# A change to a kernel

A Trainium2 kernel in raw Bass. Each change is traced through the code before it is run; then its result is given, and at the end why.

## The inputs

The reference program's inputs, by name, type and shape:

~~~text
L0_attn_x: float32 [1, 2048, 128]
L0_attn_w_qkv: float32 [128, 384]
L0_attn_w_o: float32 [128, 128]
L0_attn_log_scale: float32 [16]
L0_ffn_w1: float32 [512, 128]
L0_ffn_b1: float32 [512]
L0_ffn_w2: float32 [128, 512]
L0_ffn_b2: float32 [128]
L1_attn_W_q: float32 [128, 128]
L1_attn_W_k: float32 [128, 128]
L1_attn_W_v: float32 [128, 128]
L1_attn_W_o: float32 [128, 128]
L1_ffn_w_gate: int32 [384, 128]
L1_ffn_w_up: int32 [384, 128]
L1_ffn_w_down: int32 [128, 384]
~~~

## The kernel

This version passes the check below. Parts that the changes do not touch are left out, as marked.

~~~python
from contextlib import ExitStack
import numpy as np
import concourse.bass as bass
from concourse import mybir
FP32, BF16, I32 = mybir.dt.float32, mybir.dt.bfloat16, mybir.dt.int32
ALU = mybir.AluOpType
ACT = mybir.ActivationFunctionType
AX = mybir.AxisListType
P = 128
T, D = 2048, 128
H, DH = 16, 8
NT = T // P
BLK = 512
TPB = BLK // P
NB = T // BLK
TPU = 2
NU = NT // TPU
HG = 4
NG = H // HG
ROWS = 64
MROW = 48
VW = 32
# ... lines 23 to 25 left out
SCALE = float(DH) ** -0.5
NEG = -1e30
FIRST = [sum(TPB * (q + 1) for q in range(b)) for b in range(NB + 1)]
STEPS = FIRST[NB]
LEAD = 20
LAG = 2
NSLOT = 16
S_BANKS, E_BANKS, O_BANK, X_BANK = 0, 4, 6, 7
TURNING = (4, 5, 7)
def block_of(step):
    return max(b for b in range(NB) if FIRST[b] <= step)
def rope_frequencies():
    gamma = np.asarray((14.134725142, 21.022039639, 25.01085758, 30.424876126), np.float32)
    inv0 = np.float32(1.0) / (gamma / gamma[0])
    inv1 = np.float32(10000.0) ** (np.float32(-2.0) * np.arange(DH // 2, dtype=np.float32) / np.float32(DH))
# ... lines 41 to 44 left out
class Chain:
    def __init__(self, eng, sem):
        self.eng, self.sem, self.n = eng, sem, 0
# ... lines 48 to 51 left out
    def mark(self, ins):
        self.n += 1
        ins.then_inc(self.sem, 1)
        return self.n
def build(nc, x_in, w_qkv, w_o0, log_scale, w1, b1, w2, b2, w_q, w_k, w_v, w_o1, w_gate, w_up, w_down, out):
    ctx = ExitStack()
    with ctx:
        def sb(name, shape, dt):
            return ctx.enter_context(nc.sbuf_tensor(name, shape, dt))
        def sem(name):
            return ctx.enter_context(nc.semaphore(name))
        X = sb("x_res", [P, NT, D], FP32)
        XN = sb("x_norm", [P, NT, D], FP32)
        ATT = XN
        VX = sb("v_all", [P, NT, H, DH + 1], FP32)
# ... lines 67 to 69 left out
        K2 = sb("k_group", [P, HG, T], BF16)
        Q1 = sb("q_group_max", [P, T], BF16)
        K1 = sb("k_group_max", [P, T], BF16)
        VG = sb("v_group", [P, NT, HG, VW], FP32)
        WORK = sb("work", [P, 11264], FP32)
        SIN = sb("sin", [P, 2, NT, H * DH // 2], FP32)
        COS = sb("cos", [P, 2, NT, H * DH // 2], FP32)
        WQKV = sb("w_qkv_sb", [P, 2, 3 * D], FP32)
        WO = sb("w_o_sb", [P, 2, D], FP32)
        W1T = sb("w1_t", [P, HID0], FP32)
        W2T = sb("w2_t", [P, C0, D], FP32)
        WGT = sb("w_gate_t", [P, HID1], FP32)
        WUT = sb("w_up_t", [P, HID1], FP32)
        WDT = sb("w_down_t", [P, C1, D], FP32)
        B1 = sb("b1_sb", [P, C0], FP32)
        B2 = sb("b2_sb", [P, D], FP32)
        IDF = sb("ident_f", [P, P], FP32)
        IDB = sb("ident_b", [P, P], BF16)
        CM = sb("causal_b", [P, P], BF16)
        STAT = sb("ln_stat", [P, NT, 6], FP32)
# ... lines 90 to 97 left out
        MT = sb("neg_max_rows", [HG * 3, 2, BLK], BF16)
        RD = sb("o_recip", [P, TPB, HG], FP32)
        PS = ctx.enter_context(nc.psum_tensor("ps", [P, 8, 512], FP32))
        def bank(n):
            return PS[:, n, :]
        def bank_bf(n):
            return PS[:, n, :].bitcast(BF16)
        def work(at, n):
            return WORK[:, at:at + n]
        PR = WORK[:, 0:NSLOT * BLK].rearrange("p (s n) -> p s n", s=NSLOT)
        OT = work(NSLOT * BLK, BLK)
        XNT = work(9216, T)
        inv0, inv1 = rope_frequencies()
        ld_x = [sem(f"x_loaded{b}") for b in range(NB)]
        ld_qkv, ld_w, ld_b = sem("w_qkv_loaded"), sem("weights_loaded"), sem("biases_loaded")
        ident_ready, scale_ready, zeroed = sem("ident_ready"), sem("scale_ready"), sem("zeroed")
# ... lines 114 to 118 left out
        POSI = sb("positions_i", [P, NT], I32)
        POSF = sb("positions_f", [P, NT], FP32)
        TH0 = sb("angles_unscaled", [P, NT, DH // 2], FP32)
# ... lines 122 to 125 left out
        TURNED = [[WQKV[:, 1, n * P:(n + 1) * P] for n in range(3)] + [WO[:, 1, :]],
                  [W1T[:, n * P:(n + 1) * P] for n in range(C0)], [W2T[:, n, :] for n in range(C0)],
                  *[[w[:, n, :] for n in range(C1)] for w in WI]]
        def load_inputs(sp):
            for b in range(NB):
                sp.dma_start(X[:, TPB * b:TPB * (b + 1), :],
                             x_in[0, BLK * b:BLK * (b + 1), :].rearrange("(i p) d -> p i d", p=P)).then_inc(ld_x[b], 16)
                if b == 0:
                    sp.dma_start(WQKV[:, 0, :], w_qkv).then_inc(ld_qkv, 16)
# ... lines 135 to 137 left out
            for n, w in enumerate((w_gate, w_up)):
                sp.dma_start(WI[n].bitcast(I32), w.rearrange("(c p) d -> p c d", p=P)).then_inc(ld_w, 16)
            sp.dma_start(WI[2].bitcast(I32), w_down.rearrange("p (c n) -> p c n", c=C1)).then_inc(ld_w, 16)
# ... lines 141 to 143 left out
        def load_biases(act):
            act.dma_start(ESC[:, :], log_scale.rearrange("(a n) -> a n", a=1).broadcast_to([P, H])).then_inc(ld_b, 16)
            act.wait_ge(ld_b, 16)
            act.activation(ESC[:, :], ESC[:, :], ACT.Exp).then_inc(scale_ready, 1)
            act.dma_start(B1[:, :], b1.rearrange("(c p) -> p c", p=P), allow_slow_non_contiguous=True).then_inc(ld_b, 16)
            act.dma_start(B2[:, :], b2.rearrange("(a n) -> a n", a=1).broadcast_to([P, D])).then_inc(ld_b, 16)
        def constants(pool):
            pool.iota(POSI[:, :], pattern=[[P, NT]], base=0, channel_multiplier=1).then_inc(pool_chain, 1)
            for m in (IDF, IDB, CM):
                pool.memset(m[:, :], 0.0).then_inc(pool_chain, 1)
            pool.wait_ge(pool_chain, 4)
            for m in (IDF, IDB):
                pool.affine_select(out=m[:, :], in_=m[:, :], compare_op=ALU.not_equal, fill=1.0,
# ... lines 157 to 166 stand in the diff
                link(eng.tensor_copy(POSF[:, :], POSI[:, :]))
            for f in range(DH // 2):
                ins = eng.tensor_scalar(TH0[:, :, f], POSF[:, :], (inv0, inv1)[layer][f], None, ALU.mult)
                last = link.mark(ins)
            eng.wait_ge(link.sem, last)
            th4 = th.rearrange("p (i h f) -> p i h f", i=NT, h=H)
            t0 = TH0[:, :, :].unsqueeze(2).broadcast_to([P, NT, H, DH // 2])
            if layer == 0:
                eng.wait_ge(scale_ready, 1)
                e = ESC[:, :].unsqueeze(1).unsqueeze(3).broadcast_to([P, NT, H, DH // 2])
                link(eng.tensor_tensor(th4, t0, e, ALU.mult))
# ... lines 178 to 182 left out
        def reduce_angles(dve, link, layer):
            th, k = (v[:, layer].rearrange("p i m -> p (i m)") for v in (SIN, COS))
            dve.wait_ge(turns_ready, layer + 1)
            c1 = 6.28125
            c2 = float(np.float32(np.round((2 * np.pi - c1) * 2 ** 21) / 2 ** 21))
            c3 = float(np.float32(2 * np.pi - c1 - c2))
            for c in (c1, c2, c3):
                link(dve.scalar_tensor_tensor(out=th, in0=k, scalar=-c, in1=th, op0=ALU.mult, op1=ALU.add))
            dve.tensor_scalar(th, th, 3.1415925, -3.1415925, ALU.min, ALU.max).then_inc(theta_ready, 1)
# ... lines 192 to 196 left out
        def cosines(eng, link, layer):
            k = COS[:, layer].rearrange("p i m -> p (i m)")
            eng.wait_ge(sin_ready, 2 * layer + 2)
            link(eng.tensor_tensor(k, k, k, ALU.mult))
            eng.tensor_scalar(k, k, -2.0, 1.0, ALU.mult, ALU.add).then_inc(tables, 1)
        def prepare_weights(dve, link):
            dve.wait_ge(ld_w, 16 * 10)
            for w in WI:
                link(dve.tensor_scalar(w, w.bitcast(I32), float(np.float32(1.0 / 127.0)), None, ALU.mult))
            for n, (s, red) in enumerate(((W1T[:, :].rearrange("p (c n) -> p c n", c=C0), P),
# ... lines 207 to 211 left out
                link(dve.tensor_reduce(al, s, AX.X, ALU.add, apply_absolute_value=True))
# ... lines 213 to 220 left out
        def turn_weights(pe, n):
# ... lines 222 to 224 left out
            if n >= 4:
                pe.wait_ge(w_kept, n - 3)
            for c, src in enumerate(TURNED[n]):
                last = pe.transpose(PS[:, n % 4, c * P:(c + 1) * P], src, IDF[:, :])
            last.then_inc(w_turned, 1)
        def keep_weights(dve, n):
            dve.wait_ge(w_turned, n + 1)
            if n == 0:
                dve.tensor_copy(WQKV[:, 1, :], PS[:, 0, 0:3 * D])
                dve.tensor_copy(WO[:, 1, :], PS[:, 0, 3 * D:4 * D]).then_inc(w_kept, 1)
            else:
# ... lines 236 to 262 stand in the diff
            return last
        def attention(layer):
            L = f"l{layer}_"
            p1_loaded = [sem(f"{L}max_operands{b}") for b in range(NB)]
            p2_loaded = [sem(f"{L}operands{b}") for b in range(NB)]
            m_written = [sem(f"{L}max_rows{b}") for b in range(NB)]
            v_loaded = sem(L + "v_group")
            s_full, s_read = sem(L + "scores_full"), sem(L + "scores_read")
            nm_ready, nm_chain, mp_ready = sem(L + "neg_max"), sem(L + "split_chain"), sem(L + "max_split")
            m_turned, m_kept = sem(L + "max_turned"), sem(L + "max_kept")
            e_full, e_done, masked = sem(L + "exp_in"), sem(L + "exp_done"), sem(L + "masked")
            pv_done, o_kept, o_turned = sem(L + "pv_done"), sem(L + "o_kept"), sem(L + "o_turned")
            recip, normalised = sem(L + "recip"), sem(L + "normalised")
            normed, turned, kept = sem(L + "normed"), sem(L + "xn_turned"), sem(L + "xn_kept")
            var_ready, root_ready = sem(L + "var"), sem(L + "root")
            qkv_ready, qk_kept, v_kept = sem(L + "qkv_ready"), sem(L + "qk_kept"), sem(L + "v_kept")
            chain, rotated, rest1, rest2 = sem(L + "op_chain"), sem(L + "rotated"), sem(L + "rest1"), sem(L + "rest2")
            high, mid, low, doubled = sem(L + "high"), sem(L + "mid"), sem(L + "low"), sem(L + "doubled")
            edge, stacked, stored = sem(L + "edge"), sem(L + "stacked"), sem(L + "stacks_stored")
            QK = work(0, NU * 512).rearrange("p (u t a n) -> p u t a n", u=NU, t=TPU, a=2)
            ROT = [work(4096 + 512 * n, 512) for n in range(2)]
            tmp = [work(5120 + 256 * n, 256).rearrange("p (a t m) -> p t a m", t=TPU, a=2) for n in range(4)]
# ... lines 285 to 290 stand in the diff
                return ASM[u % 2].rearrange("p a t h c -> p (a t h) c")[:, :, DH * n:DH * (n + 1)]
            def part(u, a, n):
                return ASM[u % 2][:, a].rearrange("p t h c -> p (t h) c")[:, :, DH * n:DH * (n + 1)]
            def words(u, a):
                return ASM[u % 2][:, a].rearrange("p t h c -> p (t h) c").bitcast(I32)\
                    .rearrange("p r (n w) -> p r n w", w=DH // 2)
            BESIDE = {3: range(0, 2), 4: range(2, 4), 5: range(4, 6), 6: range(6, 9), 7: range(9, 12)}
# ... lines 298 to 304 stand in the diff
                b = block_of(t)
                c, q = divmod(t - FIRST[b], TPB)
                return b, c, q, (BLK if c < b else P * (q + 1))
            def exp_step(s):
                b = block_of(s)
                kt = s - FIRST[b]
                return b, kt, P * max(0, kt - TPB * b)
            def beside(g, s, nxt):
                return (g, s + LEAD) if s < LEAD else (nxt, s - LEAD) if nxt is not None else None
            def maxima_ended(g, s, nxt, ago):
                t = s + LEAD - ago
# ... lines 316 to 337 left out
            USES = []
# ... lines 339 to 345 left out
            def max_bank(g, b):
                at = FIRST[b + 1] - 1 - LEAD + M_TURN
                return X_BANK if isinstance(g, int) and g == 0 and at < 0 else turning_bank(at, "max", b)
            def out_bank(b):
                return turning_bank(FIRST[b + 1] - 1 + O_TURN, "out", b)
            def bank_free(g, s, kind, n, prev):
                at = USES.index((s, kind, n)) - len(TURNING)
                while True:
                    if at < 0 and prev is None:
                        return e_done, 0
                    s, kind, n = USES[at % len(USES)]
                    before = 0 if at >= 0 else -1
# ... lines 358 to 367 left out
                    at -= len(TURNING)
            with nc.Block() as block:
                @block.sync
                def _(sp):
                    if layer == 0:
                        load_inputs(sp)
                    def load_max(g, b):
                        cols = slice(BLK * b, BLK * (b + 1))
                        for j in range(HG):
                            rows = slice(ROWS * (j % 2), ROWS * (j % 2) + 32)
# ... lines 378 to 381 left out
                    def load_exp(g, b):
                        cols = slice(BLK * b, BLK * (b + 1))
                        for j in range(2):
                            rows = slice(ROWS * j, ROWS * (j + 1))
                            sp.dma_start(K2[rows, j:HG:2, cols], KA[rows, bass.ds(g * 2, 2), cols]).then_inc(p2_loaded[b], 16)
                        sp.dma_start(Q2[:, :, cols], QA[:, bass.ds(g * 2, 2), cols]).then_inc(p2_loaded[b], 16)
                    def write_max(g, b):
                        wait_for(sp, m_kept, g * NB + (b + 1))
                        wait_for(sp, p2_loaded[b], g * 48 + 48)
                        for j in range(HG):
                            at = ROWS * (j % 2) + MROW
                            sp.dma_start(Q2[at:at + 3, j // 2, BLK * b:BLK * (b + 1)], MT[3 * j:3 * j + 3, b % 2, :])\
                              .then_inc(m_written[b], 16)
# ... lines 395 to 403 stand in the diff
                        for b in range(NB):
                            wait_for(sp, s_full, g * (2 * STEPS) + 2 * (FIRST[NB - 1] + TPB * (b + 1)))
                            load_max(g + 1, b)
                        write_max(g, 3)
                        for b in range(NB):
                            wait_for(sp, e_full, g * (4 * STEPS) + 4 * (FIRST[NB - 1] + TPB * (b + 1)))
                            load_exp(g + 1, b)
                            if b < 2:
                                write_max(g + 1, b)
                    write_max(NG - 1, 2)
                    write_max(NG - 1, 3)
# ... lines 415 to 419 left out
                def _(pe):
                    def maxima(g, t, pairs=(0, 1)):
# ... lines 422 to 424 left out
                        at = P * (TPB * b + q)
                        for pair in pairs:
                            wait_for(pe, s_read, g * (2 * STEPS) + (2 * t + pair - 1))
                            for j in (2 * pair, 2 * pair + 1):
                                rows = slice(32 * j, 32 * j + 32)
                                last = pe.matmul(PS[:, S_BANKS + j, 0:w], Q1[rows, at:at + P],
                                                 K1[rows, BLK * c:BLK * c + w], start=True, stop=(c < b))
                            if c == b:
                                for j in (2 * pair, 2 * pair + 1):
                                    last = pe.matmul(PS[:, S_BANKS + j, w - P:w], IDB[:, :], CM[:, :],
                                                     start=False, stop=True)
                            last.then_inc(s_full, 1)
                    def turn_max(g, b, at=None):
                        wait_for(pe, mp_ready, g * NB + (b + 1))
                        if at is None:
                            wait_for(pe, m_kept, b)
                        else:
                            wait_for(pe, *bank_free(*at))
                        for q in range(TPB):
                            last = pe.transpose(bank_bf(max_bank(g, b))[0:3 * HG, q * P:(q + 1) * P],
                                                MP[:, q, :, :].rearrange("p j n -> p (j n)"), IDB[:, :])
                        last.then_inc(m_turned, 1)
                    def scores(g, s, j, prev):
# ... lines 448 to 452 left out
                        pe.matmul(PS[:, turning_bank(s, "exp", j), 0:BLK - q0], K2[:, j, kt * P:(kt + 1) * P],
                                  Q2[:, j // 2, BLK * b + q0:BLK * (b + 1)], start=True, stop=True).then_inc(e_full, 1)
                    def product(g, s):
# ... lines 456 to 462 left out
                        for j in range(HG):
                            last = pe.matmul(PS[VW * j:VW * (j + 1), O_BANK, q0:BLK], VG[:, kt, j, :],
                                             PR[:, (4 * s + j) % NSLOT, 0:BLK - q0],
                                             start=(kt == 0), stop=(kt == TPB * (b + 1) - 1))
                        last.then_inc(pv_done, 1)
                    def turn_output(g, b, at=None):
                        wait_for(pe, o_kept, g * NB + (b + 1))
                        if at is not None:
                            wait_for(pe, *bank_free(*at))
                        for q in range(TPB):
                            last = pe.transpose(PS[:, out_bank(b), q * P:(q + 1) * P], OT[:, q * P:(q + 1) * P], IDF[:, :])
                        last.then_inc(o_turned, 1)
# ... lines 475 to 478 left out
                    def step(g, s, prev, nxt):
                        at = beside(g, s, nxt)
                        scores(g, s, 0, prev)
                        if at:
                            maxima(*at, (0,))
# ... lines 484 to 489 left out
                        if at:
                            maxima(*at, (1,))
# ... lines 492 to 499 left out
                    def turn(b):
                        pe.wait_ge(normed, b + 1)
                        if b >= 2:
                            pe.wait_ge(kept, b - 1)
                        for t in range(TPB):
                            last = pe.transpose(PS[:, O_BANK + b % 2, t * P:(t + 1) * P], XN[:, TPB * b + t, :], IDF[:, :])
                        last.then_inc(turned, 1)
                    def project(u):
                        pe.wait_ge(kept, u // 2 + 1)
                        if u >= 2:
# ... lines 510 to 522 stand in the diff
                                pe.wait_ge(stored, n - 2)
                            for k in range(4):
                                for t in range(TPU):
                                    h = 8 * (f % 2) + 2 * k
                                    last = pe.transpose(
                                        bank_bf(E_BANKS + n % 3)[:, (TPU * k + t) * P:(TPU * k + t + 1) * P],
                                        ASM[u % 2][:, f // 2, t, h:h + 2, :].rearrange("p h c -> p (h c)"), IDB[:, :])
                            last.then_inc(stacked, 1)
                    pe.wait_ge(ident_ready, 3)
# ... lines 532 to 543 stand in the diff
                    for t in BEHIND:
                        lead(0, t)
                    pe.wait_ge(stored, 4 * NU)
                    pe.wait_ge(m_kept, 2)
                    drive(pe, step)
                    for s in range(STEPS - LAG, STEPS):
                        product(NG - 1, s)
                    pe.wait_ge(normalised, NG * NB - 1)
                    pe.wait_ge(m_kept, NG * NB)
                    turn_output(NG - 1, NB - 1)
                @block.vector
                def _(dve):
                    def reduce(g, t):
# ... lines 557 to 559 left out
                        for pair in range(2):
                            wait_for(dve, s_full, g * (2 * STEPS) + (2 * t + pair + 1))
                            dve.tensor_reduce(MX[:, c, q, 2 * pair:2 * pair + 2],
                                              PS[:, S_BANKS + 2 * pair:S_BANKS + 2 * pair + 2, 0:w], AX.X, ALU.max)\
                               .then_inc(s_read, 1)
                        if t in M_END:
                            wait_for(dve, s_read, g * (2 * STEPS) + 2 * (t + 1))
                            wait_for(dve, mp_ready, g * NB + b)
                            dve.tensor_reduce(NM[:, :], MX[:, 0:b + 1, :, :].rearrange("p c q j -> p (q j) c"),
                                              AX.X, ALU.max, negate=True).then_inc(nm_ready, 1)
                    def keep_max(g, b):
# ... lines 571 to 573 left out
                        dve.tensor_copy(MT[:, b % 2, :], bank_bf(max_bank(g, b))[0:3 * HG, 0:BLK]).then_inc(m_kept, 1)
                    def normalise(g, b):
                        wait_for(dve, o_turned, g * NB + (b + 1))
                        o = bank(out_bank(b)).rearrange("p (q j c) -> p q j c", q=TPB, j=HG)
                        dve.reciprocal(RD[:, :, :], o[:, :, :, DH]).then_inc(recip, 1)
                        wait_for(dve, recip, g * NB + (b + 1))
                        dst = ATT[:, TPB * b:TPB * (b + 1), bass.ds(g * (HG * DH), HG * DH)]
                        dve.tensor_tensor(dst.rearrange("p q (j d) -> p q j d", d=DH), o[:, :, :, 0:DH],
                                          RD[:, :, :].unsqueeze(3).broadcast_to([P, TPB, HG, DH]), ALU.mult)\
# ... lines 583 to 587 left out
                    def step(g, s, prev, nxt):
                        if at := beside(g, s, nxt):
                            reduce(*at)
                        if at := maxima_ended(g, s, nxt, M_TURN):
                            keep_max(*at)
                        if at := block_ended(g, s, prev, O_TURN):
                            normalise(*at)
                        if layer == 0 and isinstance(g, int) and g == NG - 1 and s == PREPARE:
# ... lines 596 to 600 left out
                            reduce_angles(dve, weights, 1)
                    def rotate(u):
                        dve.wait_ge(qk_kept, u + 1)
                        x1, x2 = (QK[:, u].rearrange("p t a (m two) -> p t a m two", two=2)[:, :, :, :, n] for n in (0, 1))
                        y1, y2 = (ROT[u % 2].rearrange("p (a t m two) -> p t a m two", a=2, t=TPU, two=2)[:, :, :, :, n]
                                  for n in (0, 1))
                        cos, sin = (v[:, layer, TPU * u:TPU * (u + 1), :].unsqueeze(2).broadcast_to([P, TPU, 2, D // 2])
                                    for v in (COS, SIN))
                        if u >= 1:
                            dve.wait_ge(rotated, u)
                        dve.tensor_tensor(tmp[0], x1, cos, ALU.mult)
                        dve.tensor_tensor(tmp[1], x2, sin, ALU.mult)
                        dve.tensor_tensor(tmp[2], x1, sin, ALU.mult)
                        link(dve.tensor_tensor(tmp[3], x2, cos, ALU.mult))
# ... lines 615 to 629 stand in the diff
                        dve.wait_ge(high, u + 1)
                        dve.tensor_tensor(rows_of(R1), rows_of(ROT[u % 2]), asm_rows(u, 0), ALU.subtract).then_inc(rest1, 1)
                        if u + 1 < NU:
                            rotate(u + 1)
                        dve.wait_ge(mid, u + 1)
                        if u >= 1:
                            dve.wait_ge(low, u)
                        dve.tensor_tensor(rows_of(R2), rows_of(R1), asm_rows(u, 3), ALU.subtract).then_inc(rest2, 1)
                        for t in BESIDE.get(u - 1, ()):
                            lead(0, t)
                    for t in (*BESIDE[NU - 1], *BEHIND):
# ... lines 641 to 644 left out
                def _(act):
                    def keep_output(g, b):
                        wait_for(act, pv_done, g * STEPS + FIRST[b + 1])
                        wait_for(act, o_turned, g * NB + b)
                        act.activation(OT[:, :], bank(O_BANK), ACT.Copy).then_inc(o_kept, 1)
                    def step(g, s, prev, nxt):
                        b, kt, q0 = exp_step(s)
                        wait_for(act, pv_done, g * STEPS + (s - NSLOT // HG + 1))
                        for j in range(HG):
                            e = 4 * s + j
                            wait_for(act, e_full, g * (4 * STEPS) + (e + 1))
                            act.activation(PR[:, e % NSLOT, 0:BLK - q0], PS[:, turning_bank(s, "exp", j), 0:BLK - q0],
                                           ACT.Exp, scale=SCALE).then_inc(e_done, 1)
                            if j == 1 and (at := block_ended(g, s, prev, O_KEEP)):
# ... lines 659 to 665 stand in the diff
                        act.activation(QK[:, u].rearrange("p t a n -> p t (a n)"), PS[:, banks, 0:2 * D], ACT.Copy)\
                           .then_inc(qk_kept, 1)
                        act.activation(VX[:, TPU * u:TPU * (u + 1), :, 0:DH],
                                       PS[:, banks, 2 * D:3 * D].rearrange("p t (h d) -> p t h d", d=DH), ACT.Copy)\
                           .then_inc(v_kept, 1)
                    def store(n):
                        u, f = divmod(n, 4)
                        act.wait_ge(stacked, n + 1)
                        dst = (QA, KA)[f // 2][:, 4 * (f % 2):4 * (f % 2) + 4, TPU * P * u:TPU * P * (u + 1)].bitcast(I32)
                        act.copy(dst, PS[:, E_BANKS + n % 3, :].bitcast(I32).rearrange("p (s n) -> p s n", s=4))\
# ... lines 676 to 692 stand in the diff
                            act.wait_ge(stacked, 4 * (u - 1))
                        act.activation(asm_rows(u, 0), rows_of(ROT[u % 2]), ACT.Copy).then_inc(high, 1)
                        if u >= 1:
                            store(4 * (u - 1))
                            store(4 * (u - 1) + 1)
                        act.wait_ge(rest1, u + 1)
                        act.activation(asm_rows(u, 3), rows_of(R1), ACT.Copy).then_inc(mid, 1)
# ... lines 700 to 705 stand in the diff
                        act.activation(part(u, 1, 4), rows_of(R2)[:, half:, :], ACT.Copy).then_inc(low, 1)
                    for f in range(4):
                        store(4 * (NU - 1) + f)
                    drive(act, step)
                    keep_output(NG - 1, NB - 1)
                @block.gpsimd
                def _(pool):
                    def load_v(g, b):
                        tiles = slice(TPB * b, TPB * (b + 1))
                        pool.tensor_copy(VG[:, tiles, :, 0:DH + 1], VX[:, tiles, bass.ds(g * HG, HG), :]).then_inc(v_loaded, 1)
                    def split_max(g, b):
# ... lines 717 to 731 left out
                    def step(g, s, prev, nxt):
# ... lines 733 to 738 left out
                            wait_for(pool, pv_done, g * STEPS)
                            load_v(g, NB - 1)
                        if kt >= TPB * b:
                            wait_for(pool, e_done, g * (4 * STEPS) + 4 * (s + 1))
                            v = PR[:, 4 * s % NSLOT:4 * s % NSLOT + HG, 0:P]
                            pool.affine_select(out=v, in_=v, compare_op=ALU.is_ge, fill=0.0, base=0,
                                               pattern=[[0, HG], [1, P]], channel_multiplier=-1).then_inc(masked, 1)
                        if at := maxima_ended(g, s, nxt, 0):
                            split_max(*at)
                    if layer == 0:
                        constants(pool)
# ... lines 750 to 763 stand in the diff
                            v = words(u, a)
                            pool.tensor_copy(v[:, :, to, :], v[:, :, 0:1, :].broadcast_to([P, TPU * H, 2, DH // 2]))
                        pool.wait_ge(mid, u + 1)
                        for a, to in ((0, 2), (1, 1)):
                            v = words(u, a)
                            last = pool.tensor_copy(v[:, :, to, :], v[:, :, 3, :])
                        last.then_inc(doubled, 1)
# ... lines 771 to 777 stand in the diff
                        lead(0, t)
                    drive(pool, step)
        def feed_forward(layer):
            L = f"l{layer}_"
            a_turned, a_kept, projected, added = (sem(L + n) for n in ("att_turned", "att_kept", "projected", "added"))
            normed, turned, kept = sem(L + "ff_normed"), sem(L + "ff_turned"), sem(L + "ff_kept")
            hid_full, hid_done, gate_done = sem(L + "hid_full"), sem(L + "hid_done"), sem(L + "gate_done")
            down, chain, stored = sem(L + "down"), sem(L + "ff_chain"), sem(L + "stored")
            var_ready, root_ready = sem(L + "ff_var"), sem(L + "ff_root")
            nh = (C0, C1)[layer]
            AT = work(0, T)
            HT = [work(2048 + 512 * n, 512) for n in range(2 * nh)]
            GT = [work(6144 + 512 * n, 512) for n in range(2)]
            with nc.Block() as block:
                def wo(pe, b):
# ... lines 793 to 795 left out
                    for t in range(TPB):
                        at = P * (TPB * b + t)
                        last = pe.matmul(PS[:, E_BANKS + b % 2, t * P:(t + 1) * P], AT[:, at:at + P], WO[:, layer, :],
                                         start=True, stop=True)
                    last.then_inc(projected, 1)
                def up(pe, b):
                    pe.wait_ge(kept, b + 1)
                    xs = XNT[:, BLK * b:BLK * (b + 1)]
                    for c in range(nh):
                        for k, w in enumerate((W1T,) if layer == 0 else (WGT, WUT)):
# ... lines 806 to 809 left out
                            pe.matmul(bank(n % 4), w[:, c * P:(c + 1) * P], xs, start=True, stop=True).then_inc(hid_full, 1)
                def back(pe, b):
# ... lines 812 to 816 left out
                    for t in range(TPB):
                        for c in range(nh):
                            last = pe.matmul(PS[:, E_BANKS + b % 2, t * P:(t + 1) * P],
                                             HT[nh * (b % 2) + c][:, t * P:(t + 1) * P], w[:, c, :],
                                             start=(c == 0), stop=(c == nh - 1))
                    last.then_inc(down, 1)
                @block.tensor
                def _(pe):
                    for b in range(NB):
                        if b >= 2:
                            pe.wait_ge(a_kept, b - 1)
                        for t in range(TPB):
                            last = pe.transpose(PS[:, O_BANK + b % 2, t * P:(t + 1) * P], ATT[:, TPB * b + t, :], IDF[:, :])
                        last.then_inc(a_turned, 1)
# ... lines 831 to 833 left out
                    for b in range(NB):
                        pe.wait_ge(normed, b + 1)
                        pe.wait_ge(a_kept, NB)
                        if b >= 2:
                            pe.wait_ge(kept, b - 1)
                        for t in range(TPB):
                            last = pe.transpose(PS[:, O_BANK + b % 2, t * P:(t + 1) * P], XN[:, TPB * b + t, :], IDF[:, :])
                        last.then_inc(turned, 1)
                        up(pe, b)
                        if b >= 1:
                            back(pe, b - 1)
                    back(pe, NB - 1)
                @block.scalar
                def _(act):
                    for b in range(NB):
# ... lines 849 to 855 stand in the diff
                    for b in range(NB):
                        act.wait_ge(turned, b + 1)
                        act.activation(XNT[:, BLK * b:BLK * (b + 1)], bank(O_BANK + b % 2), ACT.Copy).then_inc(kept, 1)
                        for c in range(nh):
                            n = nh * b + c
                            if layer == 0:
                                act.wait_ge(hid_full, n + 1)
                                if b >= 2:
                                    act.wait_ge(down, b - 1)
                                act.activation(HT[nh * (b % 2) + c], bank(n % 4), ACT.Gelu, bias=B1[:, c:c + 1])\
                                   .then_inc(hid_done, 1)
                            else:
# ... lines 868 to 870 left out
                                act.activation(GT[n % 2], bank(2 * n % 4), ACT.Silu).then_inc(gate_done, 1)
                def add(dve, link, b):
                    dve.wait_ge(down, b + 1)
                    x = X[:, TPB * b:TPB * (b + 1), :]
                    o = bank(E_BANKS + b % 2).rearrange("p (t d) -> p t d", t=TPB)
                    if layer == 0:
                        tmp = XN[:, TPB * b:TPB * (b + 1), :]
                        link(dve.tensor_tensor(tmp, o, B2[:, :].unsqueeze(1).broadcast_to([P, TPB, D]), ALU.add))
                        dve.tensor_tensor(x, x, tmp, ALU.add).then_inc(added, 1)
                    else:
                        dve.tensor_tensor(x, x, o, ALU.add).then_inc(added, 1)
                @block.vector
                def _(dve):
                    link = Chain(dve, chain)
                    for b in range(NB):
                        dve.wait_ge(projected, b + 1)
                        x = X[:, TPB * b:TPB * (b + 1), :].rearrange("p t d -> p (t d)")
# ... lines 888 to 897 stand in the diff
                        if layer == 1:
                            for c in range(nh):
                                n = nh * b + c
                                dve.wait_ge(gate_done, n + 1)
                                dve.wait_ge(hid_full, 2 * n + 2)
                                if b >= 2:
                                    dve.wait_ge(down, b - 1)
                                dve.tensor_tensor(HT[nh * (b % 2) + c], GT[n % 2], bank((2 * n + 1) % 4), ALU.mult)\
                                   .then_inc(hid_done, 1)
                            if b >= 1:
                                add(dve, link, b - 1)
# ... lines 909 to 913 left out
                def _(sp):
                    if layer == 1:
                        for b in range(NB):
                            sp.wait_ge(added, NB + b + 1)
                            sp.dma_start(out[0, BLK * b:BLK * (b + 1), :].rearrange("(i p) d -> p i d", p=P),
                                         X[:, TPB * b:TPB * (b + 1), :]).then_inc(stored, 16)
                        sp.wait_ge(stored, 16 * NB)
        for layer in range(2):
# ... lines 922 to 926 left out
def kernel(**inputs):
# ... lines 928 to 937 left out
    args.append(nc.dram_tensor("out_x", (1, T, D), _mybir.dt.float32, kind="ExternalOutput").ap())
# ... lines 939 to 941 left out
~~~

## The check

Each version is built for the chip and then run in the instruction-level simulator with its race detector on. The run must end, and the outputs must be finite and agree with the reference within bounds. A version can fail by a data race, a semaphore race, a deadlock, NaN or inf, wrong values, a read of memory that it has not written, or a refusal by the build. The simulator fills memory that was never written with NaN and refuses most reads of bytes that still belong to an earlier tile.

## Change 1, to the kernel above

~~~diff
--- before.py
+++ after.py
@@ -157,10 +157,6 @@
                                    base=0, pattern=[[-1, P]], channel_multiplier=1).then_inc(ident_ready, 1)
             pool.affine_select(out=CM[:, :], in_=CM[:, :], compare_op=ALU.is_ge, fill=NEG,
                                base=0, pattern=[[-1, P]], channel_multiplier=1).then_inc(ident_ready, 1)
-        def zeros(pool):
-            pool.memset(K2[:, :, :].bitcast(I32), 0).then_inc(zeroed, 1)
-            pool.memset(VG[:, :, :, :], 0.0).then_inc(zeroed, 1)
-            pool.memset(VX[:, :, :, DH:DH + 1], 1.0).then_inc(zeroed, 1)
         def angles(eng, link, layer):
             th, k = (v[:, layer].rearrange("p i m -> p (i m)") for v in (SIN, COS))
             if layer == 0:
@@ -236,27 +232,31 @@
                 dst = (W1T[:, :], W2T[:, :, :].rearrange("p c n -> p (c n)"), WGT[:, :], WUT[:, :],
                        WDT[:, :, :].rearrange("p c n -> p (c n)"))[n - 1]
                 dve.tensor_copy(dst, PS[:, n % 4, 0:dst.shape[1]]).then_inc(w_kept, 1)
-        def row_statistics(dve, link, b, var_ready):
-            ts = slice(TPB * b, TPB * (b + 1))
-            for i in range(TPB * b, TPB * (b + 1)):
-                n = link.mark(dve.bn_stats(STAT[:, i, :], X[:, i, :]))
-            for i in range(TPB * b, TPB * (b + 1)):
-                dve.wait_ge(link.sem, n)
+        def row_statistics(dve, link, blocks, var_ready, loaded=None):
+            ts = slice(TPB * blocks[0], TPB * (blocks[-1] + 1))
+            for b in blocks:
+                if loaded:
+                    dve.wait_ge(loaded[b], 16)
+                for i in range(TPB * b, TPB * (b + 1)):
+                    n = link.mark(dve.bn_stats(STAT[:, i, :], X[:, i, :]))
+            dve.wait_ge(link.sem, n)
+            for i in range(ts.start, ts.stop):
                 m = link.mark(dve.bn_aggr(MV[:, i, :], STAT[:, i, :]))
             dve.wait_ge(link.sem, m)
             dve.tensor_scalar(VAR[:, ts], MV[:, ts, 1], EPS, None, ALU.add).then_inc(var_ready, 1)
-        def root(act, b, var_ready, root_ready):
-            ts = slice(TPB * b, TPB * (b + 1))
-            act.wait_ge(var_ready, b + 1)
+        def root(act, n, blocks, var_ready, root_ready):
+            ts = slice(TPB * blocks[0], TPB * (blocks[-1] + 1))
+            act.wait_ge(var_ready, n)
             act.activation(ROOT[:, ts], VAR[:, ts], ACT.Sqrt).then_inc(root_ready, 1)
-        def normalise_rows(dve, link, b, root_ready):
-            ts = slice(TPB * b, TPB * (b + 1))
-            dve.wait_ge(root_ready, b + 1)
+        def invert_roots(dve, link, n, blocks, root_ready):
+            ts = slice(TPB * blocks[0], TPB * (blocks[-1] + 1))
+            dve.wait_ge(root_ready, n)
             link(dve.reciprocal(RSTD[:, ts], ROOT[:, ts]))
             link(dve.tensor_tensor(ROOT[:, ts], RSTD[:, ts], RSTD[:, ts], ALU.mult))
             link(dve.tensor_tensor(ROOT[:, ts], ROOT[:, ts], VAR[:, ts], ALU.mult))
             link(dve.tensor_scalar(ROOT[:, ts], ROOT[:, ts], -0.5, 1.5, ALU.mult, ALU.add))
             link(dve.tensor_tensor(RSTD[:, ts], RSTD[:, ts], ROOT[:, ts], ALU.mult))
+        def normalise_rows(dve, b):
             for i in range(TPB * b, TPB * (b + 1)):
                 last = dve.tensor_scalar(XN[:, i, :], X[:, i, :], MV[:, i, 0:1], RSTD[:, i:i + 1],
                                          ALU.subtract, ALU.mult)
@@ -285,6 +285,7 @@
             R1, R2 = work(6144, 512), work(6656, 512)
             ASM = [work(7168 + 2048 * n, 2048).bitcast(BF16).rearrange("p (a t h c) -> p a t h c", t=TPU, a=2, h=H)
                    for n in range(2)]
+            XNV = VG[:, :, :, :].rearrange("p i j c -> p (i j c)")
             def rows_of(v):
                 return v.rearrange("p (r d) -> p r d", d=DH)
             def asm_rows(u, n):
@@ -298,7 +299,6 @@
             BEHIND = range(12, LEAD)
             M_END = {FIRST[b + 1] - 1: b for b in range(NB)}
             PREPARE = 28
-            ANGLES_AT = 2
             TURN_WEIGHTS = {30: (0,), 35: (1, 2, 3), 36: (4, 5)}
             M_TURN, O_TURN, O_KEEP = 2, 4, 2
             def max_step(t):
@@ -395,9 +395,10 @@
                     for b in range(NB):
                         sp.wait_ge(stored, 8 * (b + 1))
                         load_max(0, b)
+                        if b == NB - 1:
+                            write_max(0, 0)
                         sp.wait_ge(zeroed, 1)
                         load_exp(0, b)
-                    write_max(0, 0)
                     write_max(0, 1)
                     with sp.Fori(0, NG - 1) as g:
                         write_max(g, 2)
@@ -510,13 +511,13 @@
                             pe.wait_ge(v_kept, u - 1)
                         for t in range(TPU):
                             at = P * (TPU * u + t)
-                            last = pe.matmul(PS[:, TPU * (u % 2) + t, 0:3 * D], XNT[:, at:at + P], WQKV[:, layer, :],
+                            last = pe.matmul(PS[:, TPU * (u % 2) + t, 0:3 * D], XNV[:, at:at + P], WQKV[:, layer, :],
                                              start=True, stop=True)
                         last.then_inc(qkv_ready, 1)
                     def stack(u):
                         pe.wait_ge(low, u + 1)
                         pe.wait_ge(doubled, u + 1)
-                        pe.wait_ge(edge, 2 + 2 * min(u, 1))
+                        pe.wait_ge(edge, min(4, 3 + u))
                         for f in range(4):
                             n = 4 * u + f
                             if n >= 3:
@@ -532,12 +533,14 @@
                     turn(0)
                     turn(1)
                     pe.wait_ge(ld_qkv, 16)
-                    for b in range(NB):
-                        project(2 * b)
-                        project(2 * b + 1)
-                        if b + 2 < NB:
-                            turn(b + 2)
+                    project(0)
+                    project(1)
+                    turn(2)
+                    turn(3)
                     for u in range(NU):
+                        if 2 * u + 3 < NU:
+                            project(2 * u + 2)
+                            project(2 * u + 3)
                         stack(u)
                         for t in BESIDE.get(u, ()):
                             lead(0, t)
@@ -615,15 +618,14 @@
                         dve.tensor_tensor(y1, tmp[0], tmp[1], ALU.subtract)
                         dve.tensor_tensor(y2, tmp[2], tmp[3], ALU.add).then_inc(rotated, 1)
                     link = Chain(dve, chain)
-                    for b in range(NB):
-                        if layer == 0:
-                            if b == ANGLES_AT:
-                                reduce_angles(dve, link, 0)
-                            dve.wait_ge(ld_x[b], 16)
-                        row_statistics(dve, link, b, var_ready)
-                        if b >= 1:
-                            normalise_rows(dve, link, b - 1, root_ready).then_inc(normed, 1)
-                    normalise_rows(dve, link, NB - 1, root_ready).then_inc(normed, 1)
+                    row_statistics(dve, link, range(NB), var_ready, ld_x if layer == 0 else None)
+                    if layer == 0:
+                        reduce_angles(dve, link, 0)
+                    invert_roots(dve, link, 1, range(NB), root_ready)
+                    for b in range(NB):
+                        normalise_rows(dve, b).then_inc(normed, 1)
+                    if layer == 0:
+                        cosines(dve, link, 0)
                     dve.wait_ge(tables, layer + 1)
                     rotate(0)
                     for u in range(NU):
@@ -659,7 +661,7 @@
                                 keep_output(*at)
                     def keep_turned(b):
                         act.wait_ge(turned, b + 1)
-                        act.activation(XNT[:, BLK * b:BLK * (b + 1)], bank(O_BANK + b % 2), ACT.Copy).then_inc(kept, 1)
+                        act.activation(XNV[:, BLK * b:BLK * (b + 1)], bank(O_BANK + b % 2), ACT.Copy).then_inc(kept, 1)
                     def keep_qkv(u):
                         act.wait_ge(qkv_ready, u + 1)
                         banks = slice(TPU * (u % 2), TPU * (u % 2) + TPU)
@@ -676,17 +678,14 @@
                            .then_inc(stored, 1)
                     if layer == 0:
                         load_biases(act)
-                    for b in range(NB):
-                        root(act, b, var_ready, root_ready)
+                    root(act, 1, range(NB), var_ready, root_ready)
                     if layer == 0:
                         sines(act, 0)
                     keep_turned(0)
                     keep_turned(1)
-                    for b in range(NB):
-                        keep_qkv(2 * b)
-                        keep_qkv(2 * b + 1)
-                        if b + 2 < NB:
-                            keep_turned(b + 2)
+                    keep_qkv(0)
+                    keep_qkv(1)
+                    keep_turned(2)
                     for u in range(NU):
                         act.wait_ge(rotated, u + 1)
                         if u >= 2:
@@ -700,6 +699,11 @@
                         if u >= 1:
                             store(4 * (u - 1) + 2)
                             store(4 * (u - 1) + 3)
+                        if u == 0:
+                            keep_turned(3)
+                        if 2 * u + 3 < NU:
+                            keep_qkv(2 * u + 2)
+                            keep_qkv(2 * u + 3)
                         act.wait_ge(rest2, u + 1)
                         half = TPU * H
                         act.activation(part(u, 0, 5), rows_of(R2)[:, 0:half, :], ACT.Copy)
@@ -750,14 +754,14 @@
                         first = Chain(pool, pool_chain)
                         first.n = 4
                         angles(pool, first, 0)
-                        cosines(pool, first, 0)
-                        zeros(pool)
                     for n in range(2):
-                        if n:
-                            pool.wait_ge(qkv_ready, NU)
-                        pool.memset(ASM[n][:, :, :, :, MROW:ROWS], 0.0).then_inc(edge, 1)
-                        pool.wait_ge(edge, 2 * n + 1)
+                        pool.memset(ASM[n].bitcast(I32)[:, :, :, :, MROW // 2:ROWS // 2], 0).then_inc(edge, 1)
+                    for n in range(2):
+                        pool.wait_ge(edge, n + 1)
                         pool.memset(ASM[n][:, 1, :, :, MROW:MROW + 3], 1.0).then_inc(edge, 1)
+                    if layer == 0:
+                        pool.memset(K2[:, :, :].bitcast(I32), 0).then_inc(zeroed, 1)
+                        pool.memset(VX[:, :, :, DH:DH + 1], 1.0).then_inc(zeroed, 1)
                     for u in range(NU):
                         pool.wait_ge(high, u + 1)
                         for a, to in ((0, slice(1, 5, 3)), (1, slice(2, 6, 3))):
@@ -771,7 +775,9 @@
                         for t in BESIDE.get(u - 1, ()):
                             lead(0, t)
                     pool.wait_ge(v_kept, NU)
-                    pool.wait_ge(zeroed, 3)
+                    pool.wait_ge(qkv_ready, NU)
+                    pool.memset(VG[:, :, :, :], 0.0).then_inc(zeroed, 1)
+                    pool.wait_ge(zeroed, 3 + layer)
                     for b in range(NB):
                         load_v(0, b)
                     for t in (*BESIDE[NU - 1], *BEHIND):
@@ -849,7 +855,7 @@
                         act.wait_ge(a_turned, b + 1)
                         act.activation(AT[:, BLK * b:BLK * (b + 1)], bank(O_BANK + b % 2), ACT.Copy).then_inc(a_kept, 1)
                     for b in range(NB):
-                        root(act, b, var_ready, root_ready)
+                        root(act, b + 1, (b,), var_ready, root_ready)
                     if layer == 0:
                         sines(act, 1)
                         act.wait_ge(ld_b, 48)
@@ -888,10 +894,12 @@
                         dve.tensor_tensor(x, x, bank(E_BANKS + b % 2), ALU.add).then_inc(added, 1)
                         dve.wait_ge(added, b + 1)
                         dve.wait_ge(a_turned, b + 1)
-                        row_statistics(dve, link, b, var_ready)
+                        row_statistics(dve, link, (b,), var_ready)
                         if b >= 1:
-                            normalise_rows(dve, link, b - 1, root_ready).then_inc(normed, 1)
-                    normalise_rows(dve, link, NB - 1, root_ready).then_inc(normed, 1)
+                            invert_roots(dve, link, b, (b - 1,), root_ready)
+                            normalise_rows(dve, b - 1).then_inc(normed, 1)
+                    invert_roots(dve, link, NB, (NB - 1,), root_ready)
+                    normalise_rows(dve, NB - 1).then_inc(normed, 1)
                     if layer == 0:
                         cosines(dve, link, 1)
                     for b in range(NB):
~~~

### Trace

1. Hunks in order.
- `zeros` removed: memsets of `K2`, `VG`, `VX`; three increments of `zeroed`.
- `row_statistics`, `root` and new `invert_roots` take block ranges; `var_ready`, `root_ready`, `ld_x`.
- `XNV`, a flat view of `VG`.
- `ANGLES_AT` removed.
- `write_max(0, 0)` moves ahead of `load_exp(0, 3)`.
- `project` reads `XNV`; `stack` waits `edge >= min(4, 3 + u)`.
- TensorE: `project(2..7)` interleaved with `stack`; banks 0-3, 4-6, 6-7.
- VectorE: one statistics pass; `cosines(…, 0)` moves here.
- `keep_turned` writes `XNV`.
- ScalarE: one `root`; `keep_turned(3)` and `keep_qkv(2..7)` move into the `u` loop.
- GpSimd: both `ASM` edge memsets early; `K2` and `VX` memsets follow.
- GpSimd: `VG` memset after `qkv_ready`; wait `3 + layer`.
- `feed_forward`: calls adapted.

2. `XNV`. Size: 16·4·32 = 2048 fp32 per partition, equal to `T`. It is fp32 SBUF, legal as ScalarE output and as matmul operand. Is each column written before it is read? `keep_turned(b)` writes 512b..512b+512. `project(u)` reads 256u..256u+256 after `kept >= u // 2 + 1`: u=0 needs 1, u=3 (768..1024) needs 2, u=7 (1792..2048) needs 4. Every read is covered. No allocation grows.

3. `VG` changes role. Can the memset clobber `XNV` early? `pool.wait_ge(qkv_ready, NU)` needs 8 increments, each attached to the last matmul of a `project`. The Trainium skill, TensorE: Matmul & The Clock Gate, states that matmuls start and end in program order, so all reads are finished. ScalarE's writes precede them through `kept`. Then `load_v` overwrites columns 0:9 of each 32 after `zeroed >= 3 + layer`. Layer 0: `K2` 1, `VX` 2, `VG` 3. Layer 1: only `VG`, giving 4. Both waits need every increment issued so far. Columns 9:32 are zero in both layers.

4. `zeroed >= 1` on SyncE guards `load_exp`'s writes to `K2`. The `K2` memset is still the first instruction to increment it. The Trainium skill, GPSIMD Engine Reference, states that an instruction completes only when all eight cores are done, and that a core starts the next instruction after its share of the current one. The `VX` memset therefore cannot complete ahead of the `K2` memset. It writes column 8 only; `keep_qkv` writes 0:8.

5. `edge`. `ASM[n]` holds 4096 bf16 = 2·2·16·64; as int32 the last dimension is 32, and 24:32 is bf16 columns 48:64. Sequence: zero ASM0 (1), zero ASM1 (2), wait 1, ones ASM0 (3), wait 2, ones ASM1 (4). Could "wait 2" be met by zero ASM0 plus ones ASM0? By the per-core order of step 4, ones ASM0 cannot finish before zero ASM1. `stack(0)` waits 3, `stack(1)` onward waits 4; these match. The removed wait `qkv_ready >= NU` protected `XNT` = `work(9216, T)`, which is `ASM[1]`. No printed attention line uses `XNT` now. Ordering against the previous `feed_forward` rests on the block boundary; the calls of `attention` and `feed_forward` are left out. The copies through `words` and `part` touch n ≤ 5, columns 0:48, apart from the edge.

6. Statistics. Attention: `var_ready` rises once, `root(act, 1, …)` waits 1, `invert_roots(…, 1, …)` waits `root_ready >= 1`; `ts` is 0:16. `loaded[b]` is waited before each block's `bn_stats`. `bn_aggr` follows `wait_ge(link.sem, n)`, and the `VAR` instruction follows the wait for `m`. The body of `link(...)` is left out. In `feed_forward`, root of block b waits b+1; at b=1 `invert_roots(dve, link, 1, (0,), …)` waits 1; the last call waits 4 for block 3. These are the old thresholds.

7. Angles in layer 0. ScalarE: `load_biases` gives `scale_ready`; GpSimd's `angles` needs it; `reduce_angles` waits `turns_ready >= 1` and gives `theta_ready`. ScalarE's `root` needs only `var_ready`, issued before `reduce_angles`. `sines` follows `root`; `cosines` on VectorE waits `sin_ready >= 2` and increments `tables`, which `dve.wait_ge(tables, 1)` then waits for before `rotate(0)`. No cycle forms. Whether left-out lines use `first` or `ANGLES_AT` cannot be read.

8. Deadlock in the interleave?
- Start: `turn(2)` needs `kept >= 1`, `turn(3)` needs 2; ScalarE gives both before `keep_qkv(0)`.
- u=0: `project(2)`, `project(3)` need `v_kept` 1 and 2, from `keep_qkv(0)`, `keep_qkv(1)`. ScalarE runs `high`, `mid`, `keep_turned(3)`, `keep_qkv(2)`, `keep_qkv(3)` (`qkv_ready` 3, 4, issued before `stack(0)`), then `low` = 1. `stack(0)` at n=3 needs `stored >= 1`; ScalarE u=1 needs `rotated >= 2`, from `rotate(1)` with `qk_kept >= 2`. Met.
- u=1: `project(4)` needs `kept` 3, `v_kept` 3; `project(5)` needs `v_kept` 4. ScalarE issues `keep_qkv(4)` after `store(3)`, which needs only `stack(0)`.
- u=2: 2·2+3 = 7 < 8, so `project(6)` (`kept` 4, `v_kept` 5) and `project(7)` (`v_kept` 6) run. `stack(1)` before them needs `stored >= 5`, from `store(4)` early in ScalarE's u=2.
- u≥3: no projection; 2+6 = 8 in total on both engines. `rotate(7)` needs `qk_kept` 8, reached at ScalarE's u=2.
Every wait has an earlier producer.

9. PSUM banks. `project(u)` reuses its bank pair after `v_kept >= u - 1`, while ScalarE reads the other pair. Does `stack(0)` at n=2 (bank 6) meet `keep_turned(2)`, which reads bank 6? `stack(0)` waits `low >= 1`, an increment issued several ScalarE instructions later. Does `maxima` (banks 0-3, first `lead` after `stack(3)`) meet `keep_qkv(7)` on banks 2-3? `stack(3)` waits `low >= 4`; `keep_qkv(7)` is issued in ScalarE's u=2, a full trip earlier. The Trainium skill, PSUM — Partial Sum Buffer, states that ScalarE's queue is strict FIFO, and both closures rest on that. `keep_turned(3)` reads bank 7 in u=0; `stack` never writes 7, and `turn_max` on `X_BANK` comes after `stack(3)`.

10. `write_max(0, 0)` waits `m_kept >= 1` and `p2_loaded[0] >= 48`. `load_exp(0, 0)` was issued at b=0: three DMAs, 48. `FIRST` = 0, 4, 12, 24, 40, so block 0's maxima end at t=3 and need only block 0's operands, loaded after `stored >= 8`. Nothing behind `m_kept` = 1 depends on `load_exp(0, 3)` in the printed lines. Its writes cover `Q2` columns 0:512; `load_exp(0, 3)` writes 1536:2048, a disjoint range.

11. Weighing. The semaphore counts agree in both layers, no cycle appears, and no read precedes its writer. The riskiest new access is the `VG` memset over live `XNV`, closed by `pool.wait_ge(qkv_ready, NU)` and then `pool.wait_ge(zeroed, 3 + layer)`. Next are bank 6 and banks 2-3, closed by `pe.wait_ge(low, u + 1)`. The remaining doubt lies in left-out lines and in the `edge` counting. The forecast is a pass.

Verdict before the run: it passes the check (chance of passing: 82 in 100).

### Result

The version passed the check.

## Why change 1 passed

A near version deadlocked:

~~~text
DeadlockException: Deadlock detected!
simulate(): machine quiescent with 44 timeline(s) still parked — deadlock:
  core 0 I-3330: parked on SemWait { wait: SyncWait { sync_type: semaphore, id: 161, ant_name: Some("l0_mid"), wait_mode: sem_ge_imm, wait_value: Some(2), wait_reg: None }, receive_overhead_ns: 11 }
  core 0 I-4143: parked on SemWait { wait: SyncWait { sync_type: semaphore, id: 153, ant_name: Some("l0_qkv_ready"), wait_mode: sem_ge_imm, wait_value: Some(5), wait_reg: None }, receive_overhead_ns: 8 }
[cut]
~~~

From that version to this one:

~~~diff
--- before.py
+++ after.py
@@ -692,9 +692,4 @@
                             act.wait_ge(stacked, 4 * (u - 1))
                         act.activation(asm_rows(u, 0), rows_of(ROT[u % 2]), ACT.Copy).then_inc(high, 1)
-                        if u == 0:
-                            keep_turned(3)
-                        if 2 * u + 3 < NU:
-                            keep_qkv(2 * u + 2)
-                            keep_qkv(2 * u + 3)
                         if u >= 1:
                             store(4 * (u - 1))
@@ -705,4 +700,9 @@
                             store(4 * (u - 1) + 2)
                             store(4 * (u - 1) + 3)
+                        if u == 0:
+                            keep_turned(3)
+                        if 2 * u + 3 < NU:
+                            keep_qkv(2 * u + 2)
+                            keep_qkv(2 * u + 3)
                         act.wait_ge(rest2, u + 1)
                         half = TPU * H
~~~

The tightest place is the new interleave of `project` and `stack` on TensorE against `keep_qkv` and `store` on ScalarE. In trip u=1 TensorE issues `project(4)` only after `stack(0)`, and `stack(0)` waits at n=3 on `pe.wait_ge(stored, n - 2)`, that is `stored >= 1`, which `store(0)` gives in ScalarE's trip u=1.

The near version placed `keep_qkv(2 * u + 2)` directly after `high` and ahead of `store(4 * (u - 1))`. At u=1 `keep_qkv(4)` waits `qkv_ready >= 5`, the value in the message for I-4143, likely that wait. The cycle is: `keep_qkv(4)` needs `project(4)`, which stands behind `stack(0)`, which needs `store(0)`, which stands behind `keep_qkv(4)`. `mid` = 2 lies behind it too, so I-3330, likely VectorE's or GpSimd's `wait_ge(mid, u + 1)`, parks as a follower.

The rule comes from the code: each engine passes its waits in program order, so a wait must not precede an increment that its producer needs. This version issues `store(0)` to `store(3)` before `keep_qkv(4)`; those need only `stacked` 1 to 4 from `stack(0)`. At u=2, `store(4)` to `store(7)` likewise precede `keep_qkv(6)`. The chip: not run.

The trace in hindsight. Step 8 decided it: it placed `keep_qkv(4)` after `store(3)` and `stack(1)`'s need for `stored >= 5` on `store(4)`, the order that the near version broke. Steps 5, 6, 7 and 10 rested on left-out lines (calls of `attention` and `feed_forward`, body of `link`, use of `first` and `ANGLES_AT`, the chain behind `m_kept`). The pass settles these and the `edge` and `zeroed` counts for the simulator only; the per-core completion order used in steps 4 and 5 and the FIFO closures of step 9 are not run on the chip.

To carry over. When a change interleaves two producer-consumer loops on the same pair of engines, run the second trip by hand and check that each moved wait stands after every increment of its own engine that the producer needs first.
